# A change to a kernel

A Trainium2 kernel in Tile. Each change is traced through the code before it is run; then its result is given, and at the end why.

## The inputs

From the reference program:

~~~python
kernel_name = 'mk_adj_preln_d2_adj_64_eb52b3'
_drawn_inputs = setup_inputs
def setup_inputs(seed: int = 0):
    np.random.seed(seed)
    _w = jnp.asarray
    def _rec_inputs():
        import jax
        import jax.numpy as jnp
        _gk = jax.random.key(seed)
        x = -0.006082 + 1.001 * jax.random.normal(jax.random.fold_in(_gk, 1), (128, 128, 64), jnp.float32)
        _a = jax.random.bernoulli(jax.random.fold_in(_gk, 2), 0.0625, (128, 128, 128))
        _a = jnp.logical_or(_a, jnp.swapaxes(_a, -1, -2))
        _a = jnp.logical_or(_a, jnp.eye(128, dtype=bool))
        _af = _a.astype(jnp.float32)
        _af = _af * jax.random.uniform(jax.random.fold_in(_gk, 3), (128, 128, 128), jnp.float32, 0.05, 4.42607)
        adj = _af
        return x, adj
    x, adj = _rec_inputs()
    def _L0_gnn_setup():
        import jax, jax.numpy as jnp
        import numpy as np
        key = jax.random.key(seed)
        ks = jax.random.split(key, 6)
        B, N, F, H, O = (2, 512, 64, 192, 64)
        x = jax.random.normal(ks[0], (B, N, F), dtype=jnp.float32)
        adj = jax.random.normal(ks[1], (B, N, N), dtype=jnp.float32)
        W1 = jax.random.normal(ks[2], (2 * F, H), dtype=jnp.float32) * (1.0 / np.sqrt(2 * F))
        b1 = jax.random.normal(ks[3], (H,), dtype=jnp.float32) * 0.02
        W2 = jax.random.normal(ks[4], (H, O), dtype=jnp.float32) * (1.0 / np.sqrt(H))
        b2 = jax.random.normal(ks[5], (O,), dtype=jnp.float32) * 0.02
        return {'x': x, 'adj': adj, 'W1': W1, 'b1': b1, 'W2': W2, 'b2': b2}
    _L0_gnn_all = _L0_gnn_setup()
    _L0_gnn_in = {k: v for k, v in _L0_gnn_all.items() if k in ('W1', 'b1', 'W2', 'b2', )}
    del _L0_gnn_all
    def _L1_gnn_setup():
        import jax, jax.numpy as jnp
        import numpy as np
        B, N, F_IN, F_OUT = (32, 2048, 64, 64)
        key = jax.random.key(seed)
        k1, k2, k3 = jax.random.split(key, 3)
        vertices = jax.random.normal(k1, (B, N, F_IN), dtype=jnp.float32)
        g_mat = jax.random.uniform(k2, (B, N, N), dtype=jnp.float32)
        W = jax.random.normal(k3, (F_OUT, F_IN), dtype=jnp.float32) * (1.0 / np.sqrt(F_IN))
        return {'vertices': vertices, 'g_mat': g_mat, 'W': W}
    _L1_gnn_all = _L1_gnn_setup()
    _L1_gnn_in = {k: v for k, v in _L1_gnn_all.items() if k in ('W', )}
    del _L1_gnn_all
    return {
        "x": x,
        "adj": adj,
        "L0_gnn_W1": _L0_gnn_in["W1"],
        "L0_gnn_b1": _L0_gnn_in["b1"],
        "L0_gnn_W2": _L0_gnn_in["W2"],
        "L0_gnn_b2": _L0_gnn_in["b2"],
        "L1_gnn_W": _L1_gnn_in["W"],
    }
def setup_inputs(seed=0):
    import zlib
    import numpy as np
    out = dict(_drawn_inputs(seed))
    spreads = {}
    factors = {}
    for name, (base, spread) in spreads.items():
        noise = np.random.default_rng([zlib.crc32(name.encode()), seed]).standard_normal(out[name].shape)
        drawn = base * np.exp(spread * noise) if base else spread * noise
        out[name] = jnp.asarray(drawn.astype(out[name].dtype))
    for name, factor in factors.items():
        out[name] = (out[name] * factor).astype(out[name].dtype)
    return out
~~~

## The kernel

This version passes the check below. Parts that the changes do not touch are left out, as marked.

~~~python
from contextlib import ExitStack
import concourse.bass as bass
import concourse.tile as tile
from concourse import mybir
from concourse.masks import make_identity
from concourse._compat import with_exitstack
F32 = mybir.dt.float32
BF16 = mybir.dt.bfloat16
I32 = mybir.dt.int32
AF = mybir.ActivationFunctionType
ALU = mybir.AluOpType
AX = mybir.AxisListType
PSUM = bass.MemoryType.PSUM
BIG = 128.0
def dense_path(tc, x, adj, W1, b1, W2, b2, W, out):
    nc = tc.nc
    B, N, F = x.shape
    H = W1.shape[1]
    O = W2.shape[1]
    P = 128
    HC = H // 2
    NJ = 4
    EPS = 1e-5
    with ExitStack() as ctx:
        const = ctx.enter_context(tc.tile_pool(name="dconst", bufs=1))
        work = ctx.enter_context(tc.tile_pool(name="dwork", bufs=2))
        ps = ctx.enter_context(tc.tile_pool(name="dps", bufs=2, space=PSUM))
        ident = const.tile([P, P], F32, tag="dident", name="dident")
        make_identity(nc, ident)
        eps = const.tile([P, 1], F32, tag="deps", name="deps")
        nc.gpsimd.memset(eps, EPS)
        wa = const.tile([F, H], F32, tag="dwa", name="dwa")
        wb = const.tile([F, H], F32, tag="dwb", name="dwb")
        w2 = const.tile([HC, 2, O], F32, tag="dw2", name="dw2")
        b1c = const.tile([HC, 2], F32, tag="db1", name="db1")
        b2s = const.tile([P, O], F32, tag="db2", name="db2")
        wl = const.tile([O, F], F32, tag="dwl", name="dwl")
        wlt = const.tile([F, O], F32, tag="dwlt", name="dwlt")
# ... lines 39 to 44 left out
        pw = ps.tile([F, O], F32, tag="dsm", name="dpw")
        nc.tensor.transpose(pw, wl, ident[0:O, 0:O])
        nc.vector.tensor_copy(wlt, pw)
        def norm(src, tag):
            sm = work.tile([P, 1], F32, tag="dsmm", name=f"dsm{tag}")
            nc.vector.tensor_reduce(sm, src, AX.X, ALU.add)
            mean = work.tile([P, 1], F32, tag="dmean", name=f"dmean{tag}")
            nc.vector.tensor_scalar(mean, sm, 1.0 / F, None, ALU.mult)
            xc = work.tile([P, F], F32, tag="dxc", name=f"dxc{tag}")
            nc.vector.tensor_scalar(xc, src, mean, None, ALU.subtract)
            sq = work.tile([P, F], F32, tag="dsq", name=f"dsq{tag}")
            nc.vector.tensor_tensor(sq, xc, xc, ALU.mult)
            vs = work.tile([P, 1], F32, tag="dvs", name=f"dvs{tag}")
            nc.vector.tensor_reduce(vs, sq, AX.X, ALU.add)
            sd = work.tile([P, 1], F32, tag="dsd", name=f"dsd{tag}")
            nc.scalar.activation(sd, vs, AF.Sqrt, bias=eps, scale=1.0 / F)
            rs = work.tile([P, 1], F32, tag="drs", name=f"drs{tag}")
            nc.vector.reciprocal(rs, sd)
            h = work.tile([P, F], F32, tag=f"dh{tag}", name=f"dh{tag}")
            nc.vector.tensor_scalar(h, xc, rs, 0.0, ALU.mult, ALU.max)
            return h
        with tc.For_i(0, B, 1) as b:
            xt = work.tile([P, F], F32, tag="dx", name="dx")
            nc.sync.dma_start(xt, x[bass.ds(b, 1)].rearrange("b n f -> n (b f)"))
            at = work.tile([P, N], F32, tag="dadj", name="dadj")
            nc.sync.dma_start(at, adj[bass.ds(b, 1)].rearrange("b j k -> j (b k)"))
            mask = work.tile([P, N], F32, tag="dmask", name="dmask")
            nc.vector.tensor_scalar(mask, at, 0.0, None, ALU.is_gt)
            h = norm(xt, "a")
            pt = ps.tile([P, P], F32, tag="dsm", name="dpt")
            nc.tensor.transpose(pt[0:F, :], h, ident)
            hT = work.tile([F, N], F32, tag="dhT", name="dhT")
            nc.vector.tensor_copy(hT, pt[0:F, :])
            pt2 = ps.tile([P, P], F32, tag="dsm", name="dpt2")
            nc.tensor.transpose(pt2, at, ident)
            aT = work.tile([P, N], F32, tag="daT", name="daT")
            nc.vector.tensor_copy(aT, pt2)
            mT = work.tile([P, N], F32, tag="dmT", name="dmT")
            nc.vector.tensor_scalar(mT, aT, 0.0, None, ALU.is_gt)
            Aq, Cq, hm = [], [], []
            for c in range(2):
                hs = slice(c * HC, (c + 1) * HC)
                pa = ps.tile([P, P], F32, tag="dsm", name=f"dpa{c}")
                nc.tensor.matmul(pa[0:HC, :], wa[:, hs], hT, start=True, stop=False)
                nc.tensor.matmul(pa[0:HC, :], wb[:, hs], hT, start=False, stop=True)
                a = work.tile([HC, N], F32, tag=f"dA{c}", name=f"dA{c}")
                nc.vector.tensor_scalar(a, pa[0:HC, :], b1c[:, c : c + 1], None, ALU.add)
                pc = ps.tile([P, P], F32, tag="dsm", name=f"dpc{c}")
                nc.tensor.matmul(pc[0:HC, :], wb[:, hs], hT, start=True, stop=True)
                cc = work.tile([HC, N], F32, tag=f"dC{c}", name=f"dC{c}")
# ... lines 95 to 97 left out
                hm.append(work.tile([HC, N], F32, tag=f"dhm{c}", name=f"dhm{c}"))
            for jb in range(N // NJ):
                mk = ps.tile([HC, NJ, N], F32, tag="dmk", name=f"dmk{jb}")
# ... lines 101 to 110 left out
                for c in range(2):
                    t = work.tile([HC, NJ, N], F32, tag="dt", name=f"dt{jb}_{c}")
# ... lines 113 to 123 left out
            py = ps.tile([P, O], F32, tag="dy", name="dpy")
# ... lines 125 to 127 left out
            x1 = work.tile([P, F], F32, tag="dx1", name="dx1")
            nc.vector.tensor_tensor(x1, py, xt, ALU.add)
            h2 = norm(x1, "b")
            pg = ps.tile([P, P], F32, tag="dsm", name="dpg")
            nc.tensor.matmul(pg[0:F, :], h2, aT, start=True, stop=True)
            ag = work.tile([F, N], F32, tag="dag", name="dag")
            nc.vector.tensor_copy(ag, pg[0:F, :])
            po = ps.tile([P, O], F32, tag="dy", name="dpo")
            nc.tensor.matmul(po, ag, wlt, start=True, stop=True)
            ot = work.tile([P, O], F32, tag="dot", name="dot")
# ... lines 138 to 151 left out
):
    nc = tc.nc
    def mm(*args, **kw):
        return tc.keep_in_program_order(nc.tensor.matmul(*args, **kw))
    def tp(*args, **kw):
        return tc.keep_in_program_order(nc.tensor.transpose(*args, **kw))
    class Engine:
        held, planned = True, False
        def __init__(self, engine):
            self.engine = engine
        def __getattr__(self, name):
            f = getattr(self.engine, name)
            def call(*args, **kw):
                ins = f(*args, **kw)
                return tc.keep_in_program_order(ins) if Engine.held else ins
            return call
    vec, act, pool, sp = (Engine(e) for e in (nc.vector, nc.scalar, nc.gpsimd, nc.sync))
    B, N, F = x.shape
    H = W1.shape[1]
    O = W2.shape[1]
    P = 128
    G = 4
    NG = B // G
    D = 6
    E = 128
    Q = 4
    QN = N // Q
    JH = 64
    ND = D * JH
    C0 = 128
    C1 = H - C0
    K3 = 3 * QN
    EPS = 1e-5
    assert N == P and F == 64 and O == F and C1 == 64 and B == NG * G
    flag = ctx.enter_context(tc.tile_pool(name="flag", bufs=1))
    ovf = flag.tile([P, G], F32, tag="ovf", name="ovf")
    vec.memset(ovf, 0.0)
    ovi = flag.tile([1, 1], I32, tag="ovi", name="ovi")
    with ExitStack() as main:
        const = main.enter_context(tc.tile_pool(name="const", bufs=1))
        loads = main.enter_context(tc.tile_pool(name="loads", bufs=2))
        grp = main.enter_context(tc.tile_pool(name="grp", bufs=2))
        one = main.enter_context(tc.tile_pool(name="one", bufs=1))
        tmp = main.enter_context(tc.tile_pool(name="tmp", bufs=2))
        ps_g = main.enter_context(tc.tile_pool(name="ps_g", bufs=1, space=PSUM))
        ps_m = main.enter_context(tc.tile_pool(name="ps_m", bufs=1, space=PSUM))
        turns = {"g": 0, "m": 0}
        def buffer(kind, key, n):
            if Engine.planned:
                return BANKS[key]
            turns[kind] += 1
            return turns[kind] % n
        def gtile(name, key=None):
            i = buffer("g", key, 3)
            return ps_g.tile([P, 2, 512], F32, tag=f"g{i}", name=name)
        def mtile(name, key=None):
            i = buffer("m", key, 2)
            return ps_m.tile([P, 512], F32, tag=f"m{i}", name=name)
        eps = const.tile([P, 1], F32, tag="eps", name="eps")
        pool.memset(eps, EPS)
        first = const.tile([P, 1], F32, tag="first", name="first")
        act.activation(first, eps, AF.Sqrt)
        w2bd = const.tile([P, 2, O], F32, tag="w2bd", name="w2bd")
        wl1 = const.tile([P, P], F32, tag="wl1", name="wl1")
        ident = const.tile([P, P], F32, tag="ident", name="ident")
        make_identity(nc, ident)
        ones = const.tile([P, P], F32, tag="ones", name="ones")
        pool.memset(ones, 1.0)
        oneb = const.tile([P, P], BF16, tag="oneb", name="oneb")
        vec.memset(oneb, 1.0)
        negb = const.tile([P, 1], BF16, tag="negb", name="negb")
        vec.memset(negb, -1.0)
        id64 = const.tile([P, 4], F32, tag="id64", name="id64")
        vec.tensor_tensor(id64, ident[:, 0:4], ident[:, F : F + 4], ALU.add)
        upper = const.tile([P, P], F32, tag="upper", name="upper")
        pool.affine_select(
            upper, ones, pattern=[[1, P]], base=0, channel_multiplier=-1,
            compare_op=ALU.is_gt, fill=0.0,
        )
        trib = const.tile([P, P], BF16, tag="trib", name="trib")
        vec.scalar_tensor_tensor(trib, ident, BIG, upper, ALU.mult, ALU.add)
        triq = const.tile([P, P], BF16, tag="triq", name="triq")
        vec.memset(triq, 0.0)
# ... lines 235 to 237 left out
        triq3 = tmp.tile([P, Q, 3, QN], BF16, tag="u0", name="triq3", bufs=1)
        for part in range(3):
            vec.tensor_copy(
                triq3[:, :, part], triq.rearrange("p (q j) -> p q j", q=Q)
            )
        pool.memset(w2bd, 0.0)
        pool.memset(wl1, 0.0)
        iov = const.tile([P, E], F32, tag="iov", name="iov")
        pool.iota(
            iov, pattern=[[1, E]], base=0, channel_multiplier=0,
            allow_small_or_imprecise_dtypes=True,
        )
        identb = const.tile([P, P], BF16, tag="identb", name="identb")
        id32 = const.tile([P, QN], F32, tag="id32", name="id32")
        id3 = const.tile([P, QN], BF16, tag="id3", name="id3")
        upb = const.tile([P, P], BF16, tag="upb", name="upb")
        ioe = const.tile([P, E], F32, tag="ioe", name="ioe")
        def constants():
            vec.tensor_scalar(ioe, iov, BIG, None, ALU.add)
            vec.tensor_reduce(
                id32, ident.rearrange("p (q j) -> p j q", q=Q), AX.X, ALU.add
            )
            vec.tensor_copy(id3, id32)
        def constants2():
            vec.tensor_copy(identb, ident)
            vec.tensor_copy(upb, upper)
        w1 = const.tile([P, 2, H], F32, tag="w1", name="w1")
        w2a = const.tile([C0, O], F32, tag="w2a", name="w2a")
        w2h = const.tile([C0, O], F32, tag="w2h", name="w2h")
        wl1t = const.tile([P, P], F32, tag="wl1t", name="wl1t")
        b2s = const.tile([P, O], F32, tag="b2s", name="b2s")
        b1c = const.tile([P, 1], F32, tag="b1c", name="b1c")
        bias = const.tile([P, H + O], F32, tag="bias", name="bias")
        wp = const.tile([P, 2 * H + O], F32, tag="wp", name="wp")
        wab = wp[:, H : 2 * H]
        biasp = const.tile([P, H + O], BF16, tag="biasp", name="biasp")
        def weight_loads():
            act.dma_start(w2a, W2[0:C0, :])
            act.dma_start(b1c, b1[0:C0].unsqueeze(1))
            act.dma_start(bias[:, 0:H], b1.unsqueeze(0).to_broadcast([P, H]))
            act.dma_start(b2s, b2.unsqueeze(0).to_broadcast([P, O]))
            for p in range(2):
                s = slice(p * F, (p + 1) * F)
                sp.dma_start(w1[s], W1.rearrange("(t f) h -> f t h", t=2))
        def weight_loads2():
            for p in range(2):
                s = slice(p * F, (p + 1) * F)
                sp.dma_start(w2bd[s, p, :], W2[C0:H, :])
                sp.dma_start(wl1[s, s], W)
        b1x = tmp.tile([P, P], F32, tag="qj", name="b1x", bufs=1)
        wT = one.tile([P, P], F32, tag="wT", name="wT")
        def weights_a():
            vec.tensor_scalar(w2h, w2a, 0.5, None, ALU.mult)
            vec.tensor_copy(b1x, b1c.to_broadcast([P, P]))
        def weights_b():
            pbw = gtile("pbw")
            mm(pbw[:, 0, 0:O], b1x, w2h, start=True, stop=True)
            vec.tensor_tensor(wab, w1[:, 0], w1[:, 1], ALU.add)
            tp(pbw[:, 1, 0:P], wab[:, 0:C0], ident)
            vec.tensor_scalar(wp[:, 0:H], w1[:, 1], -1.0, None, ALU.mult)
            vec.tensor_copy(wT, pbw[:, 1, 0:P])
            return pbw
        def weights_b2(pbw):
            pc = mtile("pc")
            mm(pc[:, 0:O], wT, w2h, start=True, stop=True)
            vec.tensor_copy(wp[:, 2 * H : 2 * H + O], pc[:, 0:O])
            vec.tensor_tensor(bias[:, H : H + O], pbw[:, 0, 0:O], b2s, ALU.add)
        left = [bias]
        def weights_c(i):
            pt = one.tile([P, H + O], BF16, tag=f"bp{i}", name=f"bp{i}")
            vec.tensor_copy(pt, left[i])
            if i == 0:
                vec.tensor_scalar(biasp, pt, id64[:, i : i + 1], None, ALU.mult)
            else:
                vec.scalar_tensor_tensor(
                    biasp, pt, id64[:, i : i + 1], biasp, ALU.mult, ALU.add
                )
            if i < 2:
                left.append(one.tile([P, H + O], F32, tag=f"br{i}", name=f"br{i}"))
                vec.tensor_tensor(left[i + 1], left[i], pt, ALU.subtract)
        def weights_d(g):
            pl = mtile("pl")
            tp(pl[:, 0:P], wl1, ident)
            vec.tensor_copy(wl1t, pl[:, 0:P])
        groups: dict[int, dict] = {}
        def bc(t, n, axis):
            shape = list(t.shape)
            shape.insert(axis, n)
            return t.unsqueeze(axis).to_broadcast(shape)
        def norm_a(src, u):
            st = tmp.tile([P, G, 6], F32, tag="st", name=f"st{u}")
            mv = tmp.tile([P, G, 2], F32, tag="mv", name=f"mv{u}")
            for b in range(G):
                vec.bn_stats(st[:, b, :], src[:, b, :])
            for b in range(G):
                vec.bn_aggr(mv[:, b, :], st[:, b, :])
            return mv
        def norm_s(mv, u):
            sd = tmp.tile([P, G], F32, tag="sd", name=f"sd{u}")
            sq = act.activation(sd, mv[:, :, 1], AF.Sqrt, bias=eps)
            if u == "a1":
                tc.keep_in_program_order(sq)
            rs = tmp.tile([P, G], F32, tag="rs", name=f"rs{u}")
            vec.reciprocal(rs, sd)
            mr = tmp.tile([P, G], F32, tag="mr", name=f"mr{u}")
            vec.scalar_tensor_tensor(mr, mv[:, :, 0], -1.0, rs, ALU.mult, ALU.mult)
            return rs, mr
        def norm_b(src, mv, to, u, scales=None):
            rs, mr = scales or norm_s(mv, u)
            for b in range(G):
                act.activation(
                    to(b), src[:, b, :], AF.Relu, bias=mr[:, b : b + 1], scale=rs[:, b : b + 1]
                )
        def root(mv, u):
            sd = tmp.tile([P, G], F32, tag="sd", name=f"sd{u}")
            act.activation(sd, mv[:, :, 1], AF.Sqrt, bias=eps)
            return sd
        def scale(mv, sd, u):
            rs = tmp.tile([P, G], F32, tag="rs", name=f"rs{u}")
            vec.reciprocal(rs, sd)
            mr = tmp.tile([P, G], F32, tag="mr", name=f"mr{u}")
            vec.scalar_tensor_tensor(mr, mv[:, :, 0], -1.0, rs, ALU.mult, ALU.mult)
            return rs, mr
        def normed(to, src, scales, b):
            rs, mr = scales
            act.activation(to, src[:, b, :], AF.Relu, bias=mr[:, b : b + 1], scale=rs[:, b : b + 1])
        def stats_a(g):
            d = groups[g]
            d["mv"] = norm_a(d["x"], f"a{g}")
        def root_a(g):
            groups[g]["sd"] = root(groups[g]["mv"], f"a{g}")
        def scale_a(g):
            d = groups[g]
            d["scales"] = scale(d["mv"], d["sd"], f"a{g}")
            d["h"] = tmp.tile([P, 2, 2, F], F32, tag="h", name=f"h{g}", bufs=1)
        def norm1(g, b):
            d = groups[g]
            normed(d["h"][:, b % 2, b // 2, :], d["x"], d["scales"], b)
        def root_b(g):
            groups[g]["sd"] = root(groups[g]["mv"], f"b{g}")
        def scale_b(g):
            d = groups[g]
            d["scales"] = scale(d["mv"], d["sd"], f"b{g}")
            d["h2"] = tmp.tile([P, G, F], F32, tag="h2", name=f"h2{g}", bufs=1)
        def norm2(g, b):
            d = groups[g]
            normed(d["h2"][:, b, :], d["x1"], d["scales"], b)
        def load(g):
            d = groups[g] = {}
            d["x"] = loads.tile([P, G, F], F32, tag="x", name=f"x{g}", bufs=3)
            sp.dma_start(d["x"], x[g * G : (g + 1) * G].rearrange("b n f -> n b f"))
            d["adj"] = loads.tile([P, G, N], F32, tag="adj", name=f"adj{g}")
            sp.dma_start(d["adj"], adj[g * G : (g + 1) * G].rearrange("b j k -> j b k"))
        def keep_busy(tile, n):
            for _ in range(n):
                mm(tile, oneb, bc(oneb, 4, 1), start=True, stop=True, skip_group_check=True)
        def adj_pe(g):
            d = groups[g]
            pt = d["pt"] = mtile(f"pt{g}", "adj_pe")
            for b in range(G):
                tp(pt[:, b * N : (b + 1) * N], d["adj"][:, b, :], ident)
        def adj_act(g):
            d = groups[g]
            d["adjT"] = grp.tile([P, G, N], F32, tag="adjT", name=f"adjT{g}", bufs=4)
            act.activation(
                d["adjT"].rearrange("k b j -> k (b j)"), d["pt"], AF.Copy
            )
        def mask(g):
            d = groups[g]
            d["maskT"] = grp.tile([P, G, N], BF16, tag="maskT", name=f"maskT{g}", bufs=4)
            vec.tensor_scalar(d["maskT"], d["adjT"], 0.0, -1.0, ALU.is_gt, ALU.mult)
        def pre_norm(g):
            d = groups[g]
            d["h"] = tmp.tile([P, 2, 2, F], F32, tag="h", name=f"h{g}", bufs=1)
            norm_b(d["x"], d["mv"], lambda b: d["h"][:, b % 2, b // 2, :], f"a{g}", d.get("scales"))
        def rank_pe(g):
            d = groups[g]
            d["pq"] = mtile(f"pq{g}", "rank_pe")
            mm(
                d["pq"], triq, d["maskT"].rearrange("k b j -> k (b j)"), start=True, stop=True
            )
        def rank_act(g):
            d = groups[g]
            d["qs"] = grp.tile([P, G, N], BF16, tag="qs", name=f"qs{g}")
            qf = d["qs"].rearrange("k b j -> k (b j)")
            act.activation(qf, d["pq"], AF.Copy)
        def over(g):
            d = groups[g]
            d["ov"] = grp.tile([P, G, N], BF16, tag="ov", name=f"ov{g}")
            vec.tensor_scalar(d["ov"], d["qs"], float(D) + BIG, None, ALU.is_ge)
        def slot(g, i):
            d = groups[g]
            if i == 0:
                d["S"] = one.tile([P, D, G * N], BF16, tag="S", name=f"S{g}")
            vec.tensor_scalar(
                d["S"][:, i], d["qs"].rearrange("k b j -> k (b j)"),
                float(i) + BIG, None, ALU.is_equal,
            )
        def slots_dma(g):
            d = groups[g]
            d["S3"] = grp.tile([K3, Q, D, G * N], BF16, tag="S3", name=f"S3{g}")
            for q in range(Q):
                for part in range(3):
                    sp.dma_start(
                        d["S3"][part * QN : (part + 1) * QN, q],
                        d["S"][q * QN : (q + 1) * QN],
                    )
        def first_ranks(g, qp):
            d = groups[g]
            pk = gtile(f"pk{g}_{qp}")
            if qp == 0:
                d["q3"] = tmp.tile([K3, Q, G * N], BF16, tag="T", name=f"q3{g}", bufs=3)
            for i in range(2):
                q = 2 * qp + i
                mm(
                    pk[0:K3, i], triq3[:, q].rearrange("k t j -> k (t j)"),
                    d["maskT"].rearrange("k b j -> k (b j)"), start=True, stop=True,
                )
            act.activation(d["q3"][:, 2 * qp : 2 * qp + 2], pk[0:K3], AF.Copy)
        def first_slots(g, q):
            d = groups[g]
            if "S3" not in d:
                d["S3"] = grp.tile([K3, Q, D, G * N], BF16, tag="S3", name=f"S3{g}")
            for i in range(D):
                vec.tensor_scalar(
                    d["S3"][:, q, i], d["q3"][:, q], float(i) + BIG, None, ALU.is_equal
                )
        def hT_pe(g):
            d = groups[g]
            ph = d["ph"] = mtile(f"ph{g}", "hT_pe")
            for r in range(2):
                tp(
                    ph[:, r * N : (r + 1) * N],
                    d["h"][:, r].rearrange("n p f -> n (p f)"),
                    ident,
                )
        def hT_act(g):
            d = groups[g]
            d["hT"] = tmp.tile([P, 2, N], F32, tag="hT", name=f"hT{g}", bufs=1)
            act.activation(
                d["hT"].rearrange("p r n -> p (r n)"), d["ph"][:, 0 : 2 * N], AF.Copy
            )
        def count_pe(g):
            d = groups[g]
            pd = d["pd"] = mtile(f"pd{g}", "count_pe")
            for b in range(G):
                mm(
                    pd[:, b : b + 1], d["maskT"][:, b, :], negb, start=True, stop=True
                )
                mm(
                    pd[:, G + b : G + b + 1], d["ov"][:, b, :], oneb[:, 0:1], start=True, stop=True
                )
        def count_dve(g):
            d = groups[g]
            pd = d["pd"]
            d["dn"] = grp.tile([P, 2, G], F32, tag="dn", name=f"dn{g}")
            vec.tensor_copy(d["dn"].rearrange("j t b -> j (t b)"), pd[:, 0 : 2 * G])
            d["ns"] = grp.tile([P, G], F32, tag="ns", name=f"ns{g}")
            vec.scalar_tensor_tensor(
                d["ns"], pd[:, G : 2 * G], float(Q * D), d["dn"][:, 0], ALU.add, ALU.subtract
            )
            d["half"] = tmp.tile([P, G], F32, tag="half", name=f"half{g}")
            vec.tensor_scalar(
                d["half"], pd[:, G : 2 * G], -0.5, 0.5, ALU.mult, ALU.add
            )
            d["nb"] = tmp.tile([P, G], BF16, tag="nb", name=f"nb{g}")
            vec.tensor_copy(d["nb"], pd[:, G : 2 * G])
        def pp_pe(g, r, between=None):
            d = groups[g]
            if r == 0:
                d["ca"] = grp.tile([P, 3, 2, G, H], BF16, tag="ca", name=f"ca{g}")
                d["z"] = grp.tile([P, G, C0], F32, tag="z", name=f"z{g}")
                d["z1"] = grp.tile([P, 2, 2, C1], F32, tag="z1", name=f"z1{g}")
                d["e"] = grp.tile([P, G, O], F32, tag="e", name=f"e{g}", bufs=3)
            pp = d["pp", r] = gtile(f"pp{g}_{r}", f"pp_pe|{r}")
            for p in range(2):
                s = slice(p * F, (p + 1) * F)
                mm(
                    pp[:, p, 0 : 2 * H + O], d["hT"][s, r], wp[s, :],
                    start=True, stop=False, skip_group_check=True,
                )
            if between:
                between()
            for p in range(2):
                s = slice(p * F, (p + 1) * F)
                mm(
                    pp[:, p, H : 2 * H + O], oneb[s, :], biasp[s, :],
                    start=False, stop=True, skip_group_check=True,
                )
        def part(g, r, i):
            return groups[g]["ca"][:, i].rearrange("n t (p r) u -> n r p t u", p=2)[:, r]
        def both(g, r):
            return groups[g]["pp", r][:, :, 0 : 2 * H].rearrange("n p (t u) -> n p t u", t=2)
        def pp_ca(g, r):
            act.activation(part(g, r, 0), both(g, r), AF.Copy)
        def pp_z(g, r):
            d = groups[g]
            for p in range(2):
                b = 2 * p + r
                for to, us, f in (
                    (d["z"][:, b], slice(0, C0), AF.Abs),
                    (d["z1"][:, r, p], slice(C0, H), AF.Relu),
                ):
                    act.activation(to, both(g, r)[:, p, 1, us], f, scale=d["ns"][:, b : b + 1])
        def pp_e(g, r):
            d = groups[g]
            for p in range(2):
                b = 2 * p + r
                vec.scalar_tensor_tensor(
                    d["e"][:, b], d["pp", r][:, p, 2 * H : 2 * H + O], d["dn"][:, 0, b : b + 1],
                    d["x"][:, b], ALU.mult, ALU.add,
                )
        def pp_rest(g, r):
            d = groups[g]
            d["rest", r] = tmp.tile([P, 2, 2, H], F32, tag="rest", name=f"rest{g}_{r}")
            vec.tensor_tensor(d["rest", r], both(g, r), part(g, r, 0), ALU.subtract)
        def pp_second(g, r):
            act.activation(part(g, r, 1), groups[g]["rest", r], AF.Copy)
        def pp_third(g, r, engines=(pool, pool)):
            rest = groups[g]["rest", r]
            for t, engine in enumerate(engines):
                engine.tensor_tensor(
                    part(g, r, 2)[:, :, t], rest[:, :, t], part(g, r, 1)[:, :, t], ALU.subtract
                )
        def pre_proj(g, r, between=None):
            pp_pe(g, r, between)
            pp_ca(g, r)
            return (
                lambda: pp_rest(g, r), lambda: pp_z(g, r), lambda: pp_e(g, r),
                lambda: pp_second(g, r), lambda *engines: pp_third(g, r, engines),
            )
        def own_pe(g):
            d = groups[g]
            pa = d["pa"] = mtile(f"pa{g}", "own_pe")
            for n, (b, jhs) in enumerate(OWN):
                o = slice(n * N + jhs[0] * JH, n * N + jhs[-1] * JH + JH)
                for i in range(3):
                    mm(
                        pa[:, o], d["ca"][:, i, 1, b, 0:C0],
                        identb[:, jhs[0] * JH : jhs[-1] * JH + JH], start=i == 0, stop=i == 2,
                    )
        def own_dve(g):
            d = groups[g]
            d["at"] = grp.tile([P, len(OWN), N], F32, tag="at", name=f"at{g}")
            for n, (b, jhs) in enumerate(OWN):
                o = slice(jhs[0] * JH, jhs[-1] * JH + JH)
                vec.tensor_copy(d["at"][:, n, o], d["pa"][:, n * N + o.start : n * N + o.stop])
        def stack(g):
            d = groups[g]
            d["k3"] = grp.tile([K3, Q, 2, G, H], BF16, tag="k3", name=f"k3{g}")
            order = [(part, q) for part in range(3) for q in range(Q)]
            if g == 0:
                order = [(part, q) for qp in range(2) for part in range(3) for q in (2 * qp, 2 * qp + 1)]
            for part, q in order:
                sp.dma_start(
                    d["k3"][part * QN : (part + 1) * QN, q],
                    d["ca"][q * QN : (q + 1) * QN, part],
                )
        def edge_pe(g):
            d = groups[g]
            pv = d["pv"] = mtile(f"pv{g}", "edge_pe")
            mm(pv[:, 0:G], upb, d["nb"], start=True, stop=True)
            mm(pv[:, G : 2 * G], oneb, d["nb"], start=True, stop=True)
        def edge_dve(g):
            d = groups[g]
            pv = d["pv"]
            vec.tensor_tensor(ovf, ovf, pv[:, G : 2 * G], ALU.max)
            mid = tmp.tile([P, G], F32, tag="mid", name=f"mid{g}")
            vec.tensor_tensor(mid, d["half"], pv[:, 0:G], ALU.subtract)
            d["mid"] = mid
        def edge_abs(g, b):
            d = groups[g]
            if b == 0:
                d["et"] = tmp.tile([P, G, E], F32, tag="et", name=f"et{g}", bufs=1)
            act.activation(d["et"][:, b, :], iov, AF.Abs, bias=d["mid"][:, b : b + 1])
        def place_pe(g):
            d = groups[g]
            pj = d["pj"] = mtile(f"pj{g}", "place_pe")
            for b in range(G):
                mm(
                    pj[:, b * N : (b + 1) * N], d["ov"][:, b, :], trib,
                    start=b == 0, stop=False, skip_group_check=True,
                )
            mm(
                pj.rearrange("j (b k) -> j b k", b=G), upb, bc(d["nb"], N, 2),
                start=False, stop=True, skip_group_check=True,
            )
        def place_act(g):
            d = groups[g]
            d["qj"] = tmp.tile([P, G, N], BF16, tag="qj", name=f"qj{g}", bufs=1)
            act.activation(d["qj"].rearrange("j b k -> j (b k)"), d["pj"], AF.Copy)
        def edge_relu(g, b):
            d = groups[g]
            act.activation(
                d["et"][:, b, :], d["et"][:, b, :], AF.Relu, bias=d["half"][:, b : b + 1]
            )
        def edge_rows(g):
            d = groups[g]
            d["R"] = grp.tile([P, G, E], BF16, tag="R", name=f"R{g}")
            act.activation(d["R"], d["et"], AF.Relu, bias=ones[:, 0:1], scale=-1.0)
        def turn_pe(g):
            d = groups[g]
            pr = d["prt"] = mtile(f"prt{g}", "turn_pe")
            for b in range(G):
                mm(
                    pr[:, b * N : (b + 1) * N], d["R"][:, b, :], identb, start=True, stop=True
                )
        def turn_act(g):
            d = groups[g]
            d["RT"] = grp.tile([P, G, N], F32, tag="RT", name=f"RT{g}")
            act.activation(d["RT"].rearrange("e b j -> e (b j)"), d["prt"], AF.Copy, scale=-1.0)
        def find_pe(g):
            d = groups[g]
            pg = d["pgq"] = mtile(f"pgq{g}", "find_pe")
            for b in range(G):
                mm(
                    pg[:, b * E : (b + 1) * E], d["qj"][:, b, :], d["R"][:, b, :],
                    start=True, stop=True,
                )
        def find_dve(g):
            d = groups[g]
            d["S2"] = grp.tile([P, G, E], BF16, tag="S2", name=f"S2{g}")
            vec.tensor_tensor(
                d["S2"], d["pgq"].rearrange("k (b e) -> k b e", b=G), bc(ioe, G, 1), ALU.is_equal
            )
        def x_pe(g, r):
            d = groups[g]
            px = d["px", r] = mtile(f"px{g}_{r}", f"x_pe|{r}")
            for p in range(2):
                b = 2 * p + r
                for t, one_hot in enumerate(("S2", "R")):
                    for i in range(3):
                        mm(
                            px[:, p * H : (p + 1) * H], d[one_hot][:, b, :], d["ca"][:, i, t, b],
                            start=t + i == 0, stop=t + i == 3,
                        )
        def x_act(g, r):
            d = groups[g]
            if r == 0:
                d["X"] = grp.tile([P, G, H], F32, tag="X", name=f"X{g}", bufs=1)
            px = d["px", r]
            pxv = px[:, 0 : 2 * H].rearrange("e (p u) -> e p u", p=2)
            act.activation(d["X"][:, r::2, 0:C0], pxv[:, :, 0:C0], AF.Abs)
            act.activation(d["X"][:, r::2, C0:H], pxv[:, :, C0:H], AF.Relu)
        def slot_sum(g):
            d = groups[g]
            d["hs"] = tmp.tile([P, G, N], F32, tag="hs", name=f"hs{g}", bufs=1)
            for p in range(2):
                bs = slice(2 * p, 2 * p + 2)
                pool.tensor_tensor(
                    d["hs"][:, bs], d["hm0"][:, 0, bs], d["hm0"][:, 1, bs], ALU.add
                )
# ... lines 690 to 703 left out
        def sum0_dve(g):
            d = groups[g]
            ph = d["pe0"]
            d["u0"] = tmp.tile([P, G, N], F32, tag="u0", name=f"u0{g}", bufs=1)
            vec.tensor_tensor(
                d["u0"], d["hs"], ph.rearrange("h (b j) -> h b j", b=G), ALU.subtract
            )
# ... lines 711 to 724 left out
        def sum1_dve(g):
            d = groups[g]
            ph = d["pe1"]
            d["u1"] = tmp.tile([P, 2, N], F32, tag="u1", name=f"u1{g}", bufs=1)
            vec.tensor_tensor(
                d["u1"], d["hm1"], ph[:, 0 : 2 * N].rearrange("h (r j) -> h r j", r=2), ALU.subtract
            )
        def y_pe(g):
            d = groups[g]
            py = d["py"] = mtile(f"py{g}", "y_pe")
# ... lines 735 to 744 left out
        def x1_dve(g):
            d = groups[g]
            d["x1"] = grp.tile([P, G, F], F32, tag="x1", name=f"x1{g}")
            vec.tensor_tensor(
                d["x1"], d["py"][:, 0 : G * O].rearrange("j (b o) -> j b o", b=G), d["e"], ALU.add
            )
        def stats_b(g):
            d = groups[g]
            d["mv"] = norm_a(d["x1"], f"b{g}")
        def agg_pe(g):
            d = groups[g]
            pg = d["pga"] = mtile(f"pga{g}", "agg_pe")
            for b in (0, 2, 1, 3):
                p, r = b // 2, b % 2
                mm(
                    pg[p * F : (p + 1) * F, r * N : (r + 1) * N], d["h2"][:, b], d["adjT"][:, b],
                    start=True, stop=True,
                )
        def agg_act(g):
            d = groups[g]
            d["agg"] = tmp.tile([P, 2, N], F32, tag="agg", name=f"agg{g}", bufs=1)
            act.activation(
                d["agg"].rearrange("p r n -> p (r n)"), d["pga"][:, 0 : 2 * N], AF.Copy
            )
        def out_pe(g):
            d = groups[g]
            po = d["po"] = mtile(f"po{g}", "out_pe")
            por = po[:, 0 : G * O].rearrange("j (p r o) -> j r p o", p=2, r=2)
            for r in range(2):
                mm(por[:, r], d["agg"][:, r], wl1t, start=True, stop=True)
        def out_dve(g):
            d = groups.pop(g)
            po = d["po"]
            ot = tmp.tile([P, G, O], F32, tag="ot", name=f"ot{g}", bufs=1)
            vec.tensor_tensor(
                ot, po[:, 0 : G * O].rearrange("j (b o) -> j b o", b=G), d["x1"], ALU.add
            )
            sp.dma_start(out[g * G : (g + 1) * G].rearrange("b n o -> n b o"), ot)
        class Job:
            def __init__(self, g, t, kind, b, jh, qp):
                self.g, self.kind, self.b, self.jh, self.qp = g, kind, b, jh, qp
                self.gt = gtile(f"g{g}_{kind}_{b}_{jh}_{qp}", t)
                self.seeded = False
                if kind == 0:
                    self.parts = [(b, slice(0, C0), slice(0, P))]
                else:
                    self.parts = [
                        (2 * p + b, slice(C0, H), slice(p * C1, (p + 1) * C1)) for p in range(2)
                    ]
            def cols(self, rows, i):
                return self.gt[rows, i, 0:ND].rearrange("h (d j) -> h d j", d=D)
            def seed(self):
                self.seeded = True
                n = [b for b, _ in OWN].index(self.b)
                own = groups[self.g]["at"][:, n, self.jh * JH : (self.jh + 1) * JH]
                act.activation(
                    self.gt[:, :, 0:ND].rearrange("h i (d j) -> h i d j", d=D),
                    bc(bc(own, D, 1), 2, 1), AF.Copy,
                )
# ... lines 804 to 824 left out
            def drain(self):
# ... lines 826 to 828 left out
                if self.kind == 0:
                    if "hm0" not in d:
                        d["hm0"] = grp.tile([P, 2, G, N], F32, tag="hm0", name=f"hm0{g}")
# ... lines 832 to 838 left out
                if key not in d:
                    d[key] = tmp.tile([P, 2, 2 * D, JH], F32, tag="T", name=f"{key}_{g}", bufs=3)
# ... lines 841 to 850 left out
                if d[key + "n"] == 2:
                    if "hm1" not in d:
                        d["hm1"] = grp.tile([P, 2, N], F32, tag="hm1", name=f"hm1{g}")
# ... lines 854 to 857 left out
        OWN = ((0, (0, 1)), (2, (0,)))
        PLAN = {
# ... lines 860 to 883 left out
        PLAN0 = {
# ... lines 885 to 905 left out
            15: "pp_second|1|1 edge_rows|1 adj_pe|2",
            16: "pp_third|1|1 own_pe|1 own_dve|1",
            17: "adj_act|2 norm1|2|2",
            19: "stack|1 find_pe|1",
            20: "norm1|2|0",
            21: "mask|2",
            22: "find_dve|1 turn_pe|1",
            23: "seed|1 turn_act|1 rank_pe|2",
        }
        BANKS = {
            0: 1, 1: 0, 2: 1, 3: 2, 4: 1, 5: 0, 6: 0, 7: 1, 8: 0, 9: 1, 10: 2, 11: 0, 12: 1,
            13: 0, 14: 1, 15: 0, 16: 1, 17: 0, 18: 2, 19: 1, 20: 0, 21: 2, 22: 1, 23: 2,
            "adj_pe": 1, "agg_pe": 0, "count_pe": 0, "edge_pe": 0, "find_pe": 1, "hT_pe": 0,
            "out_pe": 0, "own_pe": 0, "place_pe": 0, "pp_pe|0": 2, "pp_pe|1": 2, "rank_pe":
            0, "sum0_pe": 1, "sum1_pe": 0, "turn_pe": 1, "x_pe|0": 0, "x_pe|1": 0, "y_pe": 1,
        }
        STEPS = {
            f.__name__: f
            for f in (
                load, adj_pe, adj_act, mask, rank_pe, rank_act, over, slot, slots_dma, hT_pe,
                hT_act, count_pe, count_dve, pp_pe, pp_ca, pp_z, pp_e, pp_rest, pp_second,
                pp_third, stack, own_pe, own_dve, edge_pe, edge_dve, edge_abs, edge_relu,
                edge_rows, place_pe, place_act, turn_pe, turn_act, find_pe, find_dve, x_pe, x_act,
                slot_sum, sum0_pe, sum0_dve, sum1_pe, sum1_dve, y_pe, x1_dve, stats_b, root_b,
# ... lines 930 to 933 left out
        def steps_of(plan, t):
            for word in plan.get(t, "").split():
                name, off, *args = word.split("|")
                yield name, int(off), *(int(a) for a in args)
        ORDER = [
            (0, 1, 0, 0), (0, 2, 0, 0), (0, 0, 1, 0), (0, 0, 1, 1),
# ... lines 940 to 945 left out
        T = len(ORDER)
        ORDER0 = []
        for jh in range(2):
            for qp in range(2):
                ORDER0 += [(0, b, jh, qp) for b in range(G)] + [(1, r, jh, qp) for r in range(2)]
        c0s = [a for a in ORDER if a[0] == 0]
        c1s = [a for a in ORDER if a[0] == 1]
        ORDERL = []
# ... lines 954 to 956 left out
        load(0)
        weight_loads()
        groups[0]["mv"] = norm_a(groups[0]["x"], "a0")
        constants2()
        groups[0]["scales"] = norm_s(groups[0]["mv"], "a0")
        weights_a()
        constants()
        adj_pe(0)
        pre_norm(0)
        adj_act(0)
        pb = weights_b()
        load(1)
        weight_loads2()
        hT_pe(0)
        hT_act(0)
        weights_b2(pb)
        mask(0)
        for i in range(3):
            weights_c(i)
        steps = [pre_proj(0, 0, lambda: first_ranks(0, 0))]
        first_slots(0, 0)
        steps[0][0]()
        steps += [pre_proj(0, 1, lambda: (rank_pe(0), rank_act(0), over(0)))]
        (residual, zs, es, second, third), (residual1, zs1, es1, second1, third1) = steps
        residual1()
        count_pe(0)
        count_dve(0)
        second()
        second1()
        third(pool, pool)
        third1(vec, vec)
        stack(0)
        first_slots(0, 1)
        adj_pe(1)
        adj_act(1)
        mask(1)
        stats_a(1)
        keep_busy(mtile("keep"), 14)
        zs()
        es()
        zs1()
        es1()
        first_ranks(0, 1)
        first_slots(0, 2)
        pre_norm(1)
        first_slots(0, 3)
        Engine.held = False
        ahead = {}
        def job(g, t):
            if (g, t) not in ahead:
                ahead[g, t] = Job(g, t, *orders(g)[t])
            return ahead[g, t]
        def orders(g):
            return ORDER0 if g == 0 else ORDERL if g == NG - 1 else ORDER
        for g in range(NG):
            Engine.held = Engine.planned = 1 <= g < NG - 1
            for t in range(T):
                job(g, t).fill()
                ahead.pop((g, t)).drain()
                for name, off, *args in steps_of(PLAN if g else PLAN0, t):
                    if name == "seed":
# ... lines 1018 to 1029 left out
        om = one.tile([P, 1], F32, tag="om", name="om")
        vec.tensor_reduce(om, ovf, AX.X, ALU.max)
        vec.tensor_scalar(ovi, om[0:1, :], float(E), None, ALU.is_gt)
    over = nc.values_load(ovi[0:1, 0:1], min_val=0, max_val=1)
    with tc.If(over > 0):
        dense_path(tc, x, adj, W1, b1, W2, b2, W, out)
_INS = ["x", "adj", "L0_gnn_W1", "L0_gnn_b1", "L0_gnn_W2", "L0_gnn_b2", "L1_gnn_W"]
_OUTS = [((128, 128, 64), "float32")]
def kernel(**inputs):
# ... lines 1039 to 1045 left out
    for name in _INS:
        a = _np.ascontiguousarray(inputs[name])
        arrays[f"in_{name}_dram"] = a
        args.append(nc.dram_tensor(f"in_{name}_dram", a.shape, _mybir.dt.from_np(a.dtype), kind="ExternalInput").ap())
    for i, (shape, dtype) in enumerate(_OUTS):
        dt = _mybir.dt.from_np(_np.dtype(dtype))
        args.append(nc.dram_tensor(f"out_{i}_dram", shape, dt, kind="ExternalOutput").ap())
# ... lines 1053 to 1058 left out
~~~

## The check

Each version is built for the chip and then run in the instruction-level simulator with its race detector on. The run must end, and the outputs must be finite and agree with the reference within bounds. A version can fail by a data race, a semaphore race, a deadlock, NaN or inf, wrong values, a read of memory that it has not written, or a refusal by the build. The simulator fills memory that was never written with NaN and refuses most reads of bytes that still belong to an earlier tile. Tile gives a tile its slot at its first write; tiles of one tag take their slots in the order in which the code first writes them, while other ready work may be reordered; a deadlock over slots is found when the kernel is built.

## Change 1, to the kernel above

~~~diff
--- before.py
+++ after.py
@@ -274,8 +274,8 @@
         def weight_loads():
             act.dma_start(w2a, W2[0:C0, :])
             act.dma_start(b1c, b1[0:C0].unsqueeze(1))
+            act.dma_start(b2s, b2.unsqueeze(0).to_broadcast([P, O]))
             act.dma_start(bias[:, 0:H], b1.unsqueeze(0).to_broadcast([P, H]))
-            act.dma_start(b2s, b2.unsqueeze(0).to_broadcast([P, O]))
             for p in range(2):
                 s = slice(p * F, (p + 1) * F)
                 sp.dma_start(w1[s], W1.rearrange("(t f) h -> f t h", t=2))
@@ -290,18 +290,20 @@
             vec.tensor_scalar(w2h, w2a, 0.5, None, ALU.mult)
             vec.tensor_copy(b1x, b1c.to_broadcast([P, P]))
         def weights_b():
-            pbw = gtile("pbw")
-            mm(pbw[:, 0, 0:O], b1x, w2h, start=True, stop=True)
+            pbw = mtile("pbw")
+            mm(pbw[:, P : P + O], b1x, w2h, start=True, stop=True)
             vec.tensor_tensor(wab, w1[:, 0], w1[:, 1], ALU.add)
-            tp(pbw[:, 1, 0:P], wab[:, 0:C0], ident)
+            tp(pbw[:, 0:P], wab[:, 0:C0], ident)
             vec.tensor_scalar(wp[:, 0:H], w1[:, 1], -1.0, None, ALU.mult)
-            vec.tensor_copy(wT, pbw[:, 1, 0:P])
             return pbw
-        def weights_b2(pbw):
-            pc = mtile("pc")
-            mm(pc[:, 0:O], wT, w2h, start=True, stop=True)
-            vec.tensor_copy(wp[:, 2 * H : 2 * H + O], pc[:, 0:O])
-            vec.tensor_tensor(bias[:, H : H + O], pbw[:, 0, 0:O], b2s, ALU.add)
+        def bias_b2(pbw):
+            vec.tensor_tensor(bias[:, H : H + O], pbw[:, P : P + O], b2s, ALU.add)
+        def weights_b1(pbw):
+            vec.tensor_copy(wT, pbw[:, 0:P])
+            groups["pc"] = mtile("pc")
+            mm(groups["pc"][:, 0:O], wT, w2h, start=True, stop=True)
+        def weights_b2():
+            vec.tensor_copy(wp[:, 2 * H : 2 * H + O], groups.pop("pc")[:, 0:O])
         left = [bias]
         def weights_c(i):
             pt = one.tile([P, H + O], BF16, tag=f"bp{i}", name=f"bp{i}")
@@ -319,7 +321,7 @@
             pl = mtile("pl")
             tp(pl[:, 0:P], wl1, ident)
             vec.tensor_copy(wl1t, pl[:, 0:P])
-        groups: dict[int, dict] = {}
+        groups: dict = {}
         def bc(t, n, axis):
             shape = list(t.shape)
             shape.insert(axis, n)
@@ -382,12 +384,17 @@
         def norm2(g, b):
             d = groups[g]
             normed(d["h2"][:, b, :], d["x1"], d["scales"], b)
-        def load(g):
+        def load_x(g):
             d = groups[g] = {}
             d["x"] = loads.tile([P, G, F], F32, tag="x", name=f"x{g}", bufs=3)
             sp.dma_start(d["x"], x[g * G : (g + 1) * G].rearrange("b n f -> n b f"))
+        def load_adj(g):
+            d = groups[g]
             d["adj"] = loads.tile([P, G, N], F32, tag="adj", name=f"adj{g}")
             sp.dma_start(d["adj"], adj[g * G : (g + 1) * G].rearrange("b j k -> j b k"))
+        def load(g):
+            load_x(g)
+            load_adj(g)
         def keep_busy(tile, n):
             for _ in range(n):
                 mm(tile, oneb, bc(oneb, 4, 1), start=True, stop=True, skip_group_check=True)
@@ -442,9 +449,9 @@
                         d["S3"][part * QN : (part + 1) * QN, q],
                         d["S"][q * QN : (q + 1) * QN],
                     )
-        def first_ranks(g, qp):
-            d = groups[g]
-            pk = gtile(f"pk{g}_{qp}")
+        def first_ranks_pe(g, qp):
+            d = groups[g]
+            pk = d["pk"] = gtile(f"pk{g}_{qp}")
             if qp == 0:
                 d["q3"] = tmp.tile([K3, Q, G * N], BF16, tag="T", name=f"q3{g}", bufs=3)
             for i in range(2):
@@ -453,7 +460,9 @@
                     pk[0:K3, i], triq3[:, q].rearrange("k t j -> k (t j)"),
                     d["maskT"].rearrange("k b j -> k (b j)"), start=True, stop=True,
                 )
-            act.activation(d["q3"][:, 2 * qp : 2 * qp + 2], pk[0:K3], AF.Copy)
+        def first_ranks_act(g, qp):
+            d = groups[g]
+            act.activation(d["q3"][:, 2 * qp : 2 * qp + 2], d["pk"][0:K3], AF.Copy)
         def first_slots(g, q):
             d = groups[g]
             if "S3" not in d:
@@ -954,52 +963,64 @@
         for i in range(4):
             ORDERL += c0s[3 * i : 3 * i + 3] + c1s[2 * i : 2 * i + 2]
         ORDERL += c0s[12:]
-        load(0)
+        load_x(0)
         weight_loads()
+        load_adj(0)
         groups[0]["mv"] = norm_a(groups[0]["x"], "a0")
-        constants2()
         groups[0]["scales"] = norm_s(groups[0]["mv"], "a0")
         weights_a()
-        constants()
-        adj_pe(0)
         pre_norm(0)
-        adj_act(0)
         pb = weights_b()
         load(1)
         weight_loads2()
+        bias_b2(pb)
+        weights_b1(pb)
+        weights_c(0)
         hT_pe(0)
+        adj_pe(0)
         hT_act(0)
-        weights_b2(pb)
+        adj_act(0)
+        weights_b2()
         mask(0)
-        for i in range(3):
-            weights_c(i)
-        steps = [pre_proj(0, 0, lambda: first_ranks(0, 0))]
+        weights_c(1)
+        weights_c(2)
+        turns["g"] = 0
+        pp_pe(0, 0, lambda: first_ranks_pe(0, 0))
+        turns["g"] = 1
+        pp_pe(0, 1)
+        rank_pe(0)
+        pp_ca(0, 0)
+        pp_ca(0, 1)
+        pp_rest(0, 0)
+        pp_rest(0, 1)
+        pp_second(0, 0)
+        pp_second(0, 1)
+        pp_third(0, 0, (pool, pool))
+        pp_third(0, 1, (vec, vec))
+        rank_act(0)
+        first_ranks_act(0, 0)
+        stack(0)
+        over(0)
+        count_pe(0)
         first_slots(0, 0)
-        steps[0][0]()
-        steps += [pre_proj(0, 1, lambda: (rank_pe(0), rank_act(0), over(0)))]
-        (residual, zs, es, second, third), (residual1, zs1, es1, second1, third1) = steps
-        residual1()
-        count_pe(0)
         count_dve(0)
-        second()
-        second1()
-        third(pool, pool)
-        third1(vec, vec)
-        stack(0)
         first_slots(0, 1)
         adj_pe(1)
+        keep_busy(mtile("keep"), 9)
+        for r in range(2):
+            pp_z(0, r)
+            pp_e(0, r)
         adj_act(1)
+        turns["g"] = -1
+        first_ranks_pe(0, 1)
+        first_ranks_act(0, 1)
+        first_slots(0, 2)
         mask(1)
+        constants2()
+        constants()
         stats_a(1)
-        keep_busy(mtile("keep"), 14)
-        zs()
-        es()
-        zs1()
-        es1()
-        first_ranks(0, 1)
-        first_slots(0, 2)
+        first_slots(0, 3)
         pre_norm(1)
-        first_slots(0, 3)
         Engine.held = False
         ahead = {}
         def job(g, t):
~~~

### Trace

1. The hunks in order.
 - `weight_loads`: the DMA into `b2s` now comes before the one into `bias[:, 0:H]`.
 - `weights_b`: `pbw` moves from a two-bank `gtile` to a one-bank `mtile`. The product goes to columns 128:192 and the transpose to columns 0:128.
 - `weights_b2` is split into `bias_b2`, `weights_b1` (`pc`, together with the `wT` copy moved out of `weights_b`) and `weights_b2` (the `wp` copy).
 - `groups` gets a looser annotation and holds `"pc"` for a while.
 - `load` is split into `load_x` and `load_adj`.
 - `first_ranks` is split into `first_ranks_pe` (writes `pk`) and `first_ranks_act` (reads `d["pk"]` into `q3`).
 - The prologue is reordered. It sets `turns["g"]` to 0, 1 and -1 by hand, `keep_busy` drops from 14 to 9, and `constants`/`constants2` move late.

2. Loads. `bias[:, 0:H]` and `b2s` are separate tiles, so exchanging their DMAs on the ACT queue changes no bytes. `load_x(0)` creates `groups[0]` and `load_adj(0)` then adds `"adj"`. `load(g)` calls both in the old order, so `load(1)` is unchanged.

3. `pbw` in one bank. An fp32 bank holds 512 columns and `P + O` = 192, so it fits. Does the transpose destroy the product? The product is a single complete matmul with start and stop. The Trainium skill's PSUM page says a first matmul clears bits, not data, and here the later transpose writes only 0:128. Columns 128:192 keep their values for `bias_b2`, which reads one PSUM operand and one SBUF operand, a legal VectorE form. The suspicion ends there.

4. The m turns. `planned` is False, so `buffer` counts with n = 2:
 - `pbw` 1 -> m1
 - `pc` 2 -> m0
 - `ph0` 3 -> m1
 - `pt0` 4 -> m0
 - `pq0` 5 -> m1
 - `pd0` 6 -> m0
 - `pt1` 7 -> m1
 - `keep` 8 -> m0

 `ph0` needs `pbw` released. Its readers, `bias_b2` and the `wT` copy, are earlier in the code.

5. `pt0` in m0 needs `pc` released, yet the reader of `pc`, `vec.tensor_copy(wp[...], groups.pop("pc")[:, 0:O])`, is written after `adj_pe(0)`. Is that a cycle? On VectorE the copy follows `bias_b2`, the `wT` copy and `weights_c(0)`, none of which needs `pt0`. `mask(0)`, which does need `adjT`, comes after the copy. TensorE has already issued the `pc` matmul before `adj_pe(0)`. With order kept per engine, TensorE stalls until the copy and then goes on. It would be a cycle only if the kept order ran across engines, which the printed lines do not settle.

6. `weights_c(0)` reads all of `bias`: columns 0:192 from the DMA and 192:256 from `bias_b2`, both earlier. `biasp` is complete after `weights_c(2)`, before the second pass of `pp_pe(0, 0)`. `wp` has all its parts: 0:H and H:2H from `weights_b`, and the last 64 columns from `weights_b2()`. Nothing unwritten is read.

7. The g turns, n = 3, `ps_g` with `bufs=1`, so each tag has exactly one slot.
 - `turns["g"] = 0`, then `pp_pe(0, 0, ...)`: `pp = d["pp", r] = gtile(...)` increments to 1 -> tag g1.
 - Inside it, `between()` runs `first_ranks_pe(0, 0)`: `pk` increments to 2 -> tag g2.
 - `turns["g"] = 1`, then `pp_pe(0, 1)`: increments to 2 -> 2 % 3 = 2 -> tag g2.

 Thus `pk0_0` and `pp0_1` share the single slot of g2, and g0 stays unused. Before the change the three were g2, g0 and g1.

8. When is the slot of g2 free for `pp0_1`? `pk0_0` is written first, by the two matmuls of `first_ranks_pe`. Its one reader is `act.activation(d["q3"][:, 2 * qp : 2 * qp + 2], d["pk"][0:K3], AF.Copy)` in `first_ranks_act(0, 0)`. So the first matmul of `pp_pe(0, 1)` has to wait for that ACT instruction.

9. Where does that ACT instruction stand? The ScalarE sequence of the new prologue is: `pp_ca(0, 0)`, `pp_ca(0, 1)`, `pp_second(0, 0)`, `pp_second(0, 1)`, `rank_act(0)`, `first_ranks_act(0, 0)`. Each goes through the wrapper `act`, whose call ends in `tc.keep_in_program_order(ins) if Engine.held else ins`. `Engine.held` is True by class default and becomes False only after `pre_norm(1)`. ACT cannot bring `first_ranks_act(0, 0)` ahead of `pp_ca(0, 1)`.

10. What does `pp_ca(0, 1)` wait for? It copies `both(0, 1)`, which is `groups[0]["pp", 1][:, :, 0 : 2 * H]`, written by the matmuls of `pp_pe(0, 1)`. The chain is then:
 - `pp_pe(0, 1)`, first matmul, waits for the release of `pk0_0` in g2;
 - that release waits for `first_ranks_act(0, 0)`;
 - that activation is kept behind `pp_ca(0, 1)`;
 - `pp_ca(0, 1)` waits for `pp_pe(0, 1)`.

 It closes on itself. Could the tiles take the slot in the other order? Tiles of one tag are first written in code order, and `pk0_0` is written inside `pp_pe(0, 0)`. TensorE instructions are kept in order too, through `mm`. Could a second slot exist? `bufs=1` denies it, and the pools use 3 x 2 + 2 = 8 banks, all of PSUM. `pp_second(0, 1)` and `rank_act(0)` lie in the same blocked stretch, since `rank_pe(0)` follows `pp_pe(0, 1)` on TensorE.

11. The remaining places, briefly.
 - `turns["g"] = -1` gives `pk0_1` the number 0 -> g0, unused so far, with its reader right after it.
 - The next `gtile` is g1, whose `pp0_0` readers (`pp_ca`, `pp_rest`, `pp_z`, `pp_e`) are all earlier in the code.
 - `keep` in m0 follows `count_dve(0)`, the last reader of `pd0`.
 - `constants2` fills `identb` and `upb`, first used in the main loop (`turn_pe`, `own_pe`, `edge_pe`, `place_pe`); `constants` fills `ioe` before `find_dve`.
 - `q3` is first written by `first_ranks_act(0, 0)` and read by `first_slots(0, 0)` later.
 - `count_pe(0)` follows `over(0)`, so `ov` is written.

 The bodies of `fill` and `drain` are left out; they come after the blocked stretch and do not bear on it.

12. Weighing. No wrong byte or illegal operand was found. The one fault is the shared g2 slot with kept ACT order, present on every schedule and met in the prologue of group 0. The late `pc` reader of step 5 could only add another cycle of the same kind. The forecast is that the build finds a deadlock over the slot of tag g2.

Verdict before the run: it deadlocks (chance of passing: 5 in 100).

### Result

The version deadlocked.

~~~text
DeadlockException: Deadlock detected!
Tile pp0_1_226 (needed by I-227, InstMatmult from kernel.py::155) is waiting for a slot of tag 'g2' of pool 'ps_g' (bufs=1); all of that tag's slots are held by pk0_0_220.
If the tiles on a line above must be live at the same time, raise bufs= for their tag or give some of them another tag.
  line 1074, in kernel: with _tile.TileContext(nc) as tc:
~~~

## Trying a fix

Steps 7 to 10 found this fault. The message confirms it: `pp0_1_226`, needed by I-227, waits for the one slot of tag 'g2' (`bufs=1`) held by `pk0_0_220`. `turns["g"] = 1` sets it off; a repair must number `pp0_1` into unused g0.

~~~diff
--- before.py
+++ after.py
@@ -987,5 +987,5 @@
         turns["g"] = 0
         pp_pe(0, 0, lambda: first_ranks_pe(0, 0))
-        turns["g"] = 1
+        turns["g"] = 2
         pp_pe(0, 1)
         rank_pe(0)
~~~

The counter goes from 2 to 3, so `pp0_1` takes g0 beside `pp0_0` in g1 and `pk0_0` in g2; `pp_ca(0, 1)` can then run before `first_ranks_act(0, 0)`. New sharing: `pk0_1` also takes g0, but every reader of `pp0_1`, through `pp_z` and `pp_e`, stands earlier. The count for the main loop is unchanged and no bank is added. The left-out loop lines and the untested later prologue remain the risk. Chance of passing: 88 in 100.

The patched version passed the check.

The pass confirms the cause and shows no second fault behind it. The patch cures the fault: `pp0_1` gets another slot than `pk0_0`, and the rest of the reordering stays. It gives up an unused g0 for `pk0_1`, which now waits for the last readers of `pp0_1`. The words "must number `pp0_1` into unused g0" were too strict: placing `first_ranks_act(0, 0)` before `pp_ca(0, 1)` would also break this cycle, and was not tried. Putting another value in place of the -1, so that `pk0_1` takes g2, would also shift the later counts and was not tried. The patched version was not run on a chip.

## Why change 1 failed

The deciding rule is Tile's: with `bufs=1`, the next tile of a tag waits for the last use of the one before, here the activation in `first_ranks_act(0, 0)`. The `act` wrapper, through `keep_in_program_order`, keeps that reader behind an activation that needs the waiting tile.

In the kernel before the change, `pk0_0` had g0 and `pp0_1` had g1, and the activation that reads `pk` stood directly behind its matmuls.

On a chip. The build stops while the instructions are being ordered, so no program exists and nothing reaches a chip.

The trace in hindsight. The forecast was right, and by the real cause. Steps 7 to 10 decided it, and they hold.

Step 5 left open whether `adj_pe(0)`, written ahead of the reader of `pc` in m0, makes a cycle if kept order spans engines. That rested on behaviour of the builder that the printed lines do not settle. The patched version keeps this order and builds, so no such cycle exists there. Step 12's "could only add another cycle of the same kind" was a conditional doubt, now closed the same way.

To carry over. When a change moves a tile's write away from its read or changes which tag a tile gets, write out each tile's tag. Then check on each in-order engine that the reader freeing a single-slot tag comes before any instruction that needs the next tile of that tag, directly or through other instructions.
